# Renumbering of the pick_done, x1_ready and stored semaphores so that each starts with one credit, with the bias handshake folded into pick_done

A Trainium2 kernel in raw Bass, reviewed for correctness before it was run.

## The reference

~~~python
import numpy as np
import jax
import jax.numpy as jnp
def _softmax(x, axis=-1):
    return jax.nn.softmax(x, axis=axis)
def _gelu(x):
    return jax.nn.gelu(x, approximate=True)
def _silu(x):
    return jax.nn.silu(x)
def _sigmoid(x):
    return jax.nn.sigmoid(x)
def _layernorm(x, axis=-1, eps=1e-05):
    m = jnp.mean(x, axis=axis, keepdims=True)
    v = jnp.var(x, axis=axis, keepdims=True)
    return (x - m) / jnp.sqrt(v + eps)
def _scatter_add(tgt, idx, src, axis=0):
    return tgt.at[idx].add(src)
def _segment_sum(src, seg, n):
    return jax.ops.segment_sum(src, seg, n)
kernel_name = 'mk_cond_resid_d2_seqx_r8_a53334'
def setup_inputs(seed: int=0):
    np.random.seed(seed)
    _w = jnp.asarray
    def _rec_inputs():
        import jax
        import jax.numpy as jnp
        _rk = jax.random.key(seed)
        x = 7.22e-05 + 1 * jax.random.normal(jax.random.fold_in(_rk, 1), (32, 32, 512), jnp.float32)
        _lenS = 32 - jax.random.randint(jax.random.fold_in(_rk, 7), (32,), 0, max(1, 32 // 4) + 1, jnp.int32)
        _lenS2 = 32 - jax.random.randint(jax.random.fold_in(_rk, 8), (32,), 0, max(1, 32 // 4) + 1, jnp.int32)
        condB_coeff = 0.00219231 + 0.0100837 * jax.random.normal(jax.random.fold_in(_rk, 11), (32,), jnp.float32)
        itok_B_0_15 = jax.random.randint(jax.random.fold_in(_rk, 13), (32,), 0, 16, jnp.int32)
        _validS = jnp.arange(32)[None, :] < _lenS[:, None]
        _validS2 = jnp.arange(32)[None, :] < _lenS2[:, None]
        _causal = jnp.tril(jnp.ones((32, 32), dtype=bool))
        mask_Bx4096x4096_ik1 = jnp.where(jnp.ones((32, 512, 512), dtype=bool), 1, 0).astype(jnp.int32)
        return (x, condB_coeff, itok_B_0_15, mask_Bx4096x4096_ik1)
    x, condB_coeff, itok_B_0_15, mask_Bx4096x4096_ik1 = _rec_inputs()
    def _L0_cond_setup():
        import jax, jax.numpy as jnp
        import numpy as np
        B, S, D_IN, D_OUT = (4, 64, 512, 512)
        key = jax.random.key(seed)
        k1, k2, k3, k4, k5 = jax.random.split(key, 5)
        hidden_states = jax.random.normal(k1, (B, S, D_IN), dtype=jnp.float32)
        W = jax.random.normal(k2, (D_OUT, D_IN), dtype=jnp.float32) * 0.02
        b = jax.random.normal(k3, (D_OUT,), dtype=jnp.float32) * 0.02
        coeff = jax.random.normal(k4, (B,), dtype=jnp.float32) * 0.01
        mask = jax.random.randint(k5, (B, D_IN, D_OUT), 0, 2, dtype=jnp.int32)
        return {'hidden_states': hidden_states, 'W': W, 'b': b, 'coeff': coeff, 'mask': mask}
    _L0_cond_all = _L0_cond_setup()
    _L0_cond_in = {k: v for k, v in _L0_cond_all.items() if k in ('W', 'b')}
    del _L0_cond_all
    def _L1_cond_setup():
        import jax, jax.numpy as jnp
        import numpy as np
        NUM_CONDITIONS = 16
        IN_CH = 32
        OUT_CH = 32
        B = 64
        T = 512
        key = jax.random.key(seed)
        k_x, k_w, k_c = jax.random.split(key, 3)
        x = jax.random.normal(k_x, (B, IN_CH, T), dtype=jnp.float32)
        bound = float(np.sqrt(6.0 / IN_CH))
        weights = jax.random.uniform(k_w, (NUM_CONDITIONS, IN_CH, OUT_CH), dtype=jnp.float32, minval=-bound, maxval=bound)
        condition = jax.random.randint(k_c, (B,), 0, NUM_CONDITIONS, dtype=jnp.int64)
        return {'x': x, 'weights': weights, 'condition': condition}
    _L1_cond_all = _L1_cond_setup()
    _L1_cond_in = {k: v for k, v in _L1_cond_all.items() if k in ('weights',)}
    del _L1_cond_all
    return {'x': x, 'condB_coeff': condB_coeff, 'itok_B_0_15': itok_B_0_15, 'mask_Bx4096x4096_ik1': mask_Bx4096x4096_ik1, 'L0_cond_W': _L0_cond_in['W'], 'L0_cond_b': _L0_cond_in['b'], 'L1_cond_weights': _L1_cond_in['weights']}
def reference(x, condB_coeff, itok_B_0_15, mask_Bx4096x4096_ik1, L0_cond_W, L0_cond_b, L1_cond_weights):
    import jax
    import jax.numpy as jnp
    def _L0_cond_ref(hidden_states, W, b, coeff, mask):
        import jax, jax.numpy as jnp
        import numpy as np
        B, S, D_IN, D_OUT = (4, 64, 512, 512)
        output = jnp.einsum('bsi,oi->bso', hidden_states, W) + b
        sign = (2 * mask - 1).astype(hidden_states.dtype)
        diff = jnp.einsum('bsi,bio->bso', hidden_states, sign)
        return output + diff * coeff[:, None, None]
    def _L1_cond_ref(x, weights, condition):
        import jax, jax.numpy as jnp
        import numpy as np
        NUM_CONDITIONS = 16
        IN_CH = 32
        OUT_CH = 32
        B = 64
        T = 512
        W = weights[condition]
        return jnp.einsum('bct,bcd->bdt', x, W)
    x = x + _L0_cond_ref(x, L0_cond_W, L0_cond_b, condB_coeff, mask_Bx4096x4096_ik1)
    x = x + _L1_cond_ref(x, L1_cond_weights, itok_B_0_15)
    return x
_drawn_inputs = setup_inputs
def setup_inputs(seed=0):
    import zlib
    import numpy as np
    out = dict(_drawn_inputs(seed))
    spreads = {}
    factors = {'L0_cond_b': 3.126}
    for name, (base, spread) in spreads.items():
        noise = np.random.default_rng([zlib.crc32(name.encode()), seed]).standard_normal(out[name].shape)
        drawn = base * np.exp(spread * noise) if base else spread * noise
        out[name] = jnp.asarray(drawn.astype(out[name].dtype))
    for name, factor in factors.items():
        out[name] = (out[name] * factor).astype(out[name].dtype)
    return out
~~~

## The kernel before

This version passed the check below.

~~~python
from contextlib import ExitStack
import concourse.bass as bass
from concourse import mybir
F32 = mybir.dt.float32
I32 = mybir.dt.int32
ALU = mybir.AluOpType
ACT = mybir.ActivationFunctionType
AX_X = mybir.AxisListType.X
P = 128
def cond_resid_kernel(
    nc: bass.Bass,
    x: bass.AP,
    coeff: bass.AP,
    cond: bass.AP,
    mask: bass.AP,
    W: bass.AP,
    bias: bass.AP,
    weights: bass.AP,
    out: bass.AP,
):
    B, S, D = x.shape
    NCOND, C, _ = weights.shape
    T = D // P
    BG = P // S
    G = B // BG
    CJ = P // C
    J = NCOND // CJ
    LAST = G - 1
    PIECES = [(0, D // 2), (D // 2, D // 4), (3 * D // 4, D // 4)]
    ACT_B = (0, 2)
    DVE_B = (1, 3)
    assert S == C and BG * S == P and T * P == D and G % 2 == 0 and J * CJ == NCOND
    x_v = x.rearrange("(g b) s d -> g (b s) d", b=BG)
    out_v = out.rearrange("(g b) s d -> g (b s) d", b=BG)
    mask_v = mask.rearrange("b (p t) o -> b p t o", t=T)
    w_v = W.rearrange("(q o) i -> o q i", o=P)
    cw_v = weights.rearrange("(j k) c d -> (k c) j d", j=J)
    with ExitStack() as ctx:
        def sb(name, shape, dt=F32):
            return ctx.enter_context(nc.sbuf_tensor(name, shape, dt))
        def pb(name, shape):
            return ctx.enter_context(nc.psum_tensor(name, shape, F32))
        def sem(name):
            return ctx.enter_context(nc.semaphore(name))
        raw = sb("raw", [P, 2 * BG, T, D], I32)
        sgn = sb("sgn", [P, 2 * BG, T, D])
        x_in = sb("x_in", [P, 2, D])
        xT = sb("xT", [P, 2, T, P])
        xsT = sb("xsT", [P, 2, T, P])
        xb = sb("xb", [P, D])
        x1 = sb("x1", [P, D])
        y = sb("y", [P, D])
        w_in = sb("w_in", [P, T, D])
        wT = sb("wT", [P, T, D])
        cw = sb("cw", [P, J, C])
        sel = sb("sel", [P, J, P])
        bd = sb("bd", [P, P])
        ident = sb("ident", [P, P])
        ident_c = sb("ident_c", [P, C])
        blocks = sb("blocks", [P, BG])
        ones = sb("ones", [1, P])
        bias_row = sb("bias_row", [1, D])
        bias_all = sb("bias_all", [P, D])
        coeff_all = sb("coeff_all", [P, B])
        cond_all = sb("cond_all", [P, B], I32)
        wrap = sb("wrap", [P, B])
        cond_f = sb("cond_f", [P, B])
        kq = sb("kq", [P, 1])
        hit = sb("hit", [P, J, B])
        acc = pb("acc", [P, D])
        trp = pb("trp", [P, T, P])
        pick = pb("pick", [P, D])
        mix = pb("mix", [P, D])
        side = [pb(f"side{n}", [P, D]) for n in range(4)]
        mask_landed = [sem(f"mask_landed{n}") for n in range(2 * BG)]
        piece_landed = [sem(f"piece_landed{n}") for n in range(len(PIECES))]
        x_landed = [sem("x_landed0"), sem("x_landed1")]
        w_landed = sem("w_landed")
        small_landed = sem("small_landed")
        cw_landed = sem("cw_landed")
        ident_zero = sem("ident_zero")
        ident_ready = sem("ident_ready")
        kq_ready = sem("kq_ready")
        ones_ready = sem("ones_ready")
        setup_step = sem("setup_step")
        tables_ready = sem("tables_ready")
        bias_spread = sem("bias_spread")
        bias_ready = sem("bias_ready")
        wT_done = sem("wT_done")
        wT_act = sem("wT_act")
        wT_dve = sem("wT_dve")
        xT_done = sem("xT_done")
        xT_ready = sem("xT_ready")
        xsT_ready = sem("xsT_ready")
        signs_act = sem("signs_act")
        signs_dve = sem("signs_dve")
        xb_ready = sem("xb_ready")
        sel_ready = sem("sel_ready")
        pick_done = sem("pick_done")
        bd_ready = sem("bd_ready")
        acc_done = sem("acc_done")
        x1_ready = sem("x1_ready")
        mix_done = sem("mix_done")
        y_ready = sem("y_ready")
        stored = sem("stored")
        block = ctx.enter_context(nc.Block())
        def piece(t, slots, lo, w):
            return t[:, slots, :, lo:lo + w]
        @block.sync
        def _(sp):
            def load_x(g, k):
                sp.dma_start(x_in[:, k, :], x_v[g, :, :]).then_inc(x_landed[k], 16)
            def load_mask(g, k, b):
                sp.dma_start(raw[:, BG * k + b, :, :], mask_v[BG * g + b, :, :, :])\
                  .then_inc(mask_landed[BG * k + b], 16)
            def free_x(g):
                sp.wait_ge(xT_done, g + 1)
                sp.wait_ge(xb_ready, g + 1)
            def free_slot(g, b):
                if b in ACT_B:
                    sp.wait_ge(signs_act, g * len(ACT_B) + ACT_B.index(b) + 1)
                else:
                    sp.wait_ge(signs_dve, g * len(DVE_B) + DVE_B.index(b) + 1)
            def store(g):
                sp.wait_ge(y_ready, g + 1)
                sp.dma_start(out_v[g, :, :], y[:, :]).then_inc(stored, 16)
            for g in range(2):
                load_x(g, g)
                for b in range(BG):
                    load_mask(g, g, b)
            def step(h, k):
                g = 2 * h + k
                free_x(g)
                load_x(g + 2, k)
                for b in range(BG):
                    free_slot(g, b)
                    load_mask(g + 2, k, b)
                store(g)
            with sp.Fori(0, (LAST - 3) // 2) as h:
                for k in range(2):
                    step(h, k)
            step((LAST - 3) // 2, 0)
            free_x(LAST - 2)
            load_x(LAST, 1)
            for n, (lo, w) in enumerate(PIECES):
                for b in range(BG):
                    if n == 0:
                        free_slot(LAST - 2, b)
                    sp.dma_start(raw[:, BG + b, :, lo:lo + w], mask_v[BG * LAST + b, :, :, lo:lo + w])\
                      .then_inc(piece_landed[n], 16)
            store(LAST - 2)
            store(LAST - 1)
            for n, (lo, w) in enumerate(PIECES):
                sp.wait_ge(y_ready, LAST + n + 1)
                sp.dma_start(out_v[LAST, :, lo:lo + w], y[:, lo:lo + w]).then_inc(stored, 16)
            sp.wait_ge(stored, 16 * (LAST + len(PIECES)))
        @block.gpsimd
        def _(pool):
            nc.gpsimd.memset(ident[:, :], 0.0).then_inc(ident_zero, 1)
            pool.wait_ge(ident_zero, 1)
            nc.gpsimd.affine_select(out=ident[:, :], in_=ident[:, :], compare_op=ALU.not_equal, fill=1.0,
                                    base=0, pattern=[[-1, P]], channel_multiplier=1).then_inc(ident_ready, 1)
            pool.wait_ge(tables_ready, 1)
            pool.wait_ge(bias_ready, 1)
            def step(h, k):
                g = 2 * h + k
                pool.wait_ge(pick_done, g)
                nc.gpsimd.tensor_tensor(
                    sel[:, :, :].rearrange("p j (b c) -> p j b c", b=BG),
                    ident_c[:, :].unsqueeze(1).unsqueeze(1).to_broadcast([P, J, BG, C]),
                    hit[:, :, bass.ds(BG * g, BG)].unsqueeze(3).to_broadcast([P, J, BG, C]),
                    ALU.mult).then_inc(sel_ready, 1)
                pool.wait_ge(x_landed[k], 16 * h + 16)
                pool.wait_ge(x1_ready, g)
                nc.gpsimd.tensor_tensor(xb[:, :], x_in[:, k, :], bias_all[:, :], ALU.add)\
                    .then_inc(xb_ready, 1)
            with pool.Fori(0, G // 2) as h:
                for k in range(2):
                    step(h, k)
        @block.scalar
        def _(act):
            act.dma_start(w_in[:, :, :], w_v).then_inc(w_landed, 16)
            act.dma_start(cond_all[:, :], cond.unsqueeze(0).to_broadcast([P, B])).then_inc(small_landed, 16)
            act.dma_start(coeff_all[:, :], coeff.unsqueeze(0).to_broadcast([P, B])).then_inc(small_landed, 16)
            act.dma_start(bias_row[:, :], bias.unsqueeze(0)).then_inc(small_landed, 16)
            act.dma_start(cw[:, :, :], cw_v).then_inc(cw_landed, 16)
            for t in range(0, T, 2):
                act.wait_ge(wT_done, t + 1)
                nc.scalar.activation(wT[:, t, :], side[t][:, :], ACT.Copy).then_inc(wT_act, 1)
            def copy_xT(h, k):
                act.wait_ge(xT_done, 2 * h + k + 1)
                nc.scalar.activation(xT[:, k, :, :], trp[:, :, :], ACT.Copy).then_inc(xT_ready, 1)
            def step(h, k):
                for b in ACT_B:
                    act.wait_ge(mask_landed[BG * k + b], 16 * h + 16)
                    nc.scalar.activation(sgn[:, BG * k + b, :, :], raw[:, BG * k + b, :, :], ACT.Copy,
                                         bias=-1.0, scale=2.0).then_inc(signs_act, 1)
                copy_xT(h + k, 1 - k)
            copy_xT(0, 0)
            with act.Fori(0, (LAST - 1) // 2) as h:
                for k in range(2):
                    step(h, k)
            step((LAST - 1) // 2, 0)
            for n, (lo, w) in enumerate(PIECES):
                act.wait_ge(piece_landed[n], 16 * BG)
                nc.scalar.activation(sgn[:, BG, :, lo:lo + w], raw[:, BG, :, lo:lo + w], ACT.Copy,
                                     bias=-1.0, scale=2.0).then_inc(signs_act, 1)
        @block.vector
        def _(dve):
            nc.vector.memset(ones[:, :], 1.0).then_inc(ones_ready, 1)
            for q in range(CJ):
                nc.vector.memset(kq[C * q:C * q + C, :], float(q)).then_inc(kq_ready, 1)
            dve.wait_ge(ident_ready, 1)
            nc.vector.tensor_reduce(ident_c[:, :], ident[:, :].rearrange("p (k c) -> p c k", c=C),
                                    AX_X, ALU.add).then_inc(setup_step, 1)
            nc.vector.tensor_reduce(blocks[:, :], ident[:, :].rearrange("p (k c) -> p k c", c=C),
                                    AX_X, ALU.add).then_inc(setup_step, 1)
            dve.wait_ge(small_landed, 48)
            nc.vector.tensor_scalar(wrap[:, :], cond_all[:, :], 0.0, float(NCOND), ALU.is_lt, ALU.mult)\
                .then_inc(setup_step, 1)
            dve.wait_ge(setup_step, 3)
            nc.vector.tensor_tensor(wrap[:, :], cond_all[:, :], wrap[:, :], ALU.add).then_inc(setup_step, 1)
            dve.wait_ge(setup_step, 4)
            nc.vector.tensor_scalar(cond_f[:, :], wrap[:, :], 0.0, float(NCOND - 1), ALU.max, ALU.min)\
                .then_inc(setup_step, 1)
            dve.wait_ge(setup_step, 5)
            dve.wait_ge(kq_ready, CJ)
            for j in range(J):
                nc.vector.tensor_scalar(hit[:, j, :], cond_f[:, :], kq[:, 0:1], float(CJ * j),
                                        ALU.subtract, ALU.is_equal).then_inc(setup_step, 1)
            dve.wait_ge(setup_step, 5 + J)
            dve.wait_ge(bias_spread, 1)
            nc.vector.tensor_copy(bias_all[:, :], pick[:, :]).then_inc(bias_ready, 1)
            nc.vector.nop().then_inc(tables_ready, 1)
            for t in range(1, T, 2):
                dve.wait_ge(wT_done, t + 1)
                nc.vector.tensor_copy(wT[:, t, :], side[t][:, :]).then_inc(wT_dve, 1)
            def scale_xT(h, k):
                g = 2 * h + k
                dve.wait_ge(xT_ready, g + 1)
                nc.vector.tensor_tensor(
                    xsT[:, k, :, :].rearrange("p t (b s) -> p t b s", b=BG),
                    xT[:, k, :, :].rearrange("p t (b s) -> p t b s", b=BG),
                    coeff_all[:, bass.ds(BG * g, BG)].unsqueeze(1).unsqueeze(3).to_broadcast([P, T, BG, S]),
                    ALU.mult).then_inc(xsT_ready, 1)
            def build_bd(g):
                dve.wait_ge(pick_done, g + 1)
                nc.vector.tensor_tensor(
                    bd[:, :].rearrange("p (b d) -> p b d", b=BG),
                    pick[:, 0:C].unsqueeze(1).to_broadcast([P, BG, C]),
                    blocks[:, :].unsqueeze(2).to_broadcast([P, BG, C]),
                    ALU.mult).then_inc(bd_ready, 1)
            def step(h, k):
                g = 2 * h + k
                for b in DVE_B:
                    dve.wait_ge(mask_landed[BG * k + b], 16 * h + 16)
                    nc.vector.tensor_scalar(sgn[:, BG * k + b, :, :], raw[:, BG * k + b, :, :], 2.0, -1.0,
                                            ALU.mult, ALU.add).then_inc(signs_dve, 1)
                build_bd(g)
                scale_xT(h + k, 1 - k)
                dve.wait_ge(xb_ready, g + 1)
                dve.wait_ge(acc_done, g + 1)
                nc.vector.tensor_tensor(x1[:, :], acc[:, :], xb[:, :], ALU.add).then_inc(x1_ready, 1)
                dve.wait_ge(mix_done, g + 1)
                dve.wait_ge(stored, 16 * g)
                nc.vector.tensor_tensor(y[:, :], mix[:, :], x1[:, :], ALU.add).then_inc(y_ready, 1)
            scale_xT(0, 0)
            with dve.Fori(0, (LAST - 1) // 2) as h:
                for k in range(2):
                    step(h, k)
            step((LAST - 1) // 2, 0)
            build_bd(LAST)
            dve.wait_ge(xb_ready, G)
            dve.wait_ge(stored, 16 * LAST)
            for n, (lo, w) in enumerate(PIECES):
                dve.wait_ge(piece_landed[n], 16 * BG)
                nc.vector.tensor_scalar(sgn[:, BG + 1:2 * BG, :, lo:lo + w], raw[:, BG + 1:2 * BG, :, lo:lo + w],
                                        2.0, -1.0, ALU.mult, ALU.add).then_inc(signs_dve, 1)
                dve.wait_ge(acc_done, LAST + n + 1)
                nc.vector.tensor_tensor(x1[:, lo:lo + w], side[n][:, 0:w], xb[:, lo:lo + w], ALU.add)\
                    .then_inc(x1_ready, 1)
                dve.wait_ge(mix_done, LAST + n + 1)
                nc.vector.tensor_tensor(y[:, lo:lo + w], mix[:, lo:lo + w], x1[:, lo:lo + w], ALU.add)\
                    .then_inc(y_ready, 1)
        @block.tensor
        def _(pe):
            pe.wait_ge(small_landed, 48)
            pe.wait_ge(ones_ready, 1)
            nc.tensor.matmul(pick[:, :], ones[:, :], bias_row[:, :], start=True, stop=True)\
                .then_inc(bias_spread, 1)
            pe.wait_ge(ident_ready, 1)
            pe.wait_ge(w_landed, 16)
            for t in range(T):
                for q in range(T):
                    last = nc.tensor.transpose(side[t][:, q * P:q * P + P],
                                               w_in[:, q, :].rearrange("p (i t) -> p t i", t=T)[:, t, :],
                                               ident[:, :])
                last.then_inc(wT_done, 1)
            def transpose_x(h, k):
                pe.wait_ge(x_landed[k], 16 * h + 16)
                for t in range(T):
                    last = nc.tensor.transpose(trp[:, t, :],
                                               x_in[:, k, :].rearrange("p (i t) -> p t i", t=T)[:, t, :],
                                               ident[:, :])
                last.then_inc(xT_done, 1)
            def gather(g):
                pe.wait_ge(sel_ready, g + 1)
                for j in range(J):
                    last = nc.tensor.matmul(pick[:, 0:C], sel[:, j, :], cw[:, j, :],
                                            start=(j == 0), stop=(j == J - 1))
                last.then_inc(pick_done, 1)
            def linear(k, bank, lo, w):
                for t in range(T):
                    nc.tensor.matmul(bank[:, 0:w], xT[:, k, t, :], wT[:, t, lo:lo + w],
                                     start=(t == 0), stop=False)
            def signed(k, bank, lo, w):
                for t in range(T):
                    for b in range(BG):
                        last = nc.tensor.matmul(bank[S * b:S * b + S, 0:w], xsT[:, k, t, S * b:S * b + S],
                                                sgn[:, BG * k + b, t, lo:lo + w],
                                                start=False, stop=(t == T - 1))
                last.then_inc(acc_done, 1)
            def step(h, k):
                g = 2 * h + k
                pe.wait_ge(xT_ready, g + 1)
                pe.wait_ge(xsT_ready, g + 1)
                linear(k, acc, 0, D)
                transpose_x(h + k, 1 - k)
                gather(g)
                pe.wait_ge(signs_act, len(ACT_B) * (g + 1))
                pe.wait_ge(signs_dve, len(DVE_B) * (g + 1))
                signed(k, acc, 0, D)
                pe.wait_ge(bd_ready, g + 1)
                pe.wait_ge(x1_ready, g + 1)
                nc.tensor.matmul(mix[:, :], bd[:, :], x1[:, :], start=True, stop=True).then_inc(mix_done, 1)
            transpose_x(0, 0)
            pe.wait_ge(cw_landed, 16)
            pe.wait_ge(wT_act, T // 2)
            pe.wait_ge(wT_dve, T // 2)
            with pe.Fori(0, (LAST - 1) // 2) as h:
                for k in range(2):
                    step(h, k)
            step((LAST - 1) // 2, 0)
            pe.wait_ge(xT_ready, G)
            pe.wait_ge(xsT_ready, G)
            for n, (lo, w) in enumerate(PIECES):
                linear(1, side[n], lo, w)
            gather(LAST)
            pe.wait_ge(bd_ready, G)
            for n, (lo, w) in enumerate(PIECES):
                pe.wait_ge(signs_act, len(ACT_B) * LAST + n + 1)
                pe.wait_ge(signs_dve, len(DVE_B) * LAST + n + 1)
                signed(1, side[n], lo, w)
                pe.wait_ge(x1_ready, LAST + n + 1)
                nc.tensor.matmul(mix[:, lo:lo + w], bd[:, :], x1[:, lo:lo + w], start=True, stop=True)\
                    .then_inc(mix_done, 1)
_INS = ["x", "condB_coeff", "itok_B_0_15", "mask_Bx4096x4096_ik1", "L0_cond_W", "L0_cond_b", "L1_cond_weights"]
def kernel(**inputs):
    import numpy as _np
    import concourse.bacc as _bacc
    from concourse import mybir as _mybir
    from concourse.bass_utils import run_bass_kernel_spmd as _run
    nc = _bacc.Bacc("TRN2", target_bir_lowering=False, num_devices=1)
    arrays, args = {}, []
    for name in _INS:
        a = _np.ascontiguousarray(inputs[name])
        arrays[f"in_{name}_dram"] = a
        args.append(nc.dram_tensor(f"in_{name}_dram", a.shape, _mybir.dt.from_np(a.dtype), kind="ExternalInput").ap())
    out = nc.dram_tensor("out_dram", inputs["x"].shape, _mybir.dt.float32, kind="ExternalOutput").ap()
    cond_resid_kernel(nc, *args, out)
    r = _run(nc, [arrays], core_ids=[0])
    return r.results[0]["out_dram"]
~~~

## The change

Some of the loop waits on `pick_done`, `x1_ready` and `stored` used thresholds that were zero on the first trip. The change gives each of these semaphores one credit before the loop, so that every threshold is positive and many of them match values the loop already needs (`g + 1`, `g + 2`). The bias broadcast matmul now supplies the credit of `pick_done`, which removes the semaphore `bias_spread`. Two `nop` instructions at the head of the vector program supply the credits of `x1_ready` and `stored`, and every later wait moves up by one unit.

~~~diff
--- before.py
+++ after.py
@@ -83,9 +83,8 @@
         kq_ready = sem("kq_ready")
         ones_ready = sem("ones_ready")
         setup_step = sem("setup_step")
         tables_ready = sem("tables_ready")
-        bias_spread = sem("bias_spread")
         bias_ready = sem("bias_ready")
         wT_done = sem("wT_done")
         wT_act = sem("wT_act")
         wT_dve = sem("wT_dve")
@@ -152,9 +151,9 @@
             store(LAST - 1)
             for n, (lo, w) in enumerate(PIECES):
                 sp.wait_ge(y_ready, LAST + n + 1)
                 sp.dma_start(out_v[LAST, :, lo:lo + w], y[:, lo:lo + w]).then_inc(stored, 16)
-            sp.wait_ge(stored, 16 * (LAST + len(PIECES)))
+            sp.wait_ge(stored, 16 * (1 + LAST + len(PIECES)))
         @block.gpsimd
         def _(pool):
             nc.gpsimd.memset(ident[:, :], 0.0).then_inc(ident_zero, 1)
             pool.wait_ge(ident_zero, 1)
@@ -163,16 +162,16 @@
             pool.wait_ge(tables_ready, 1)
             pool.wait_ge(bias_ready, 1)
             def step(h, k):
                 g = 2 * h + k
-                pool.wait_ge(pick_done, g)
+                pool.wait_ge(pick_done, g + 1)
                 nc.gpsimd.tensor_tensor(
                     sel[:, :, :].rearrange("p j (b c) -> p j b c", b=BG),
                     ident_c[:, :].unsqueeze(1).unsqueeze(1).to_broadcast([P, J, BG, C]),
                     hit[:, :, bass.ds(BG * g, BG)].unsqueeze(3).to_broadcast([P, J, BG, C]),
                     ALU.mult).then_inc(sel_ready, 1)
                 pool.wait_ge(x_landed[k], 16 * h + 16)
-                pool.wait_ge(x1_ready, g)
+                pool.wait_ge(x1_ready, g + 1)
                 nc.gpsimd.tensor_tensor(xb[:, :], x_in[:, k, :], bias_all[:, :], ALU.add)\
                     .then_inc(xb_ready, 1)
             with pool.Fori(0, G // 2) as h:
                 for k in range(2):
@@ -206,8 +205,10 @@
                 nc.scalar.activation(sgn[:, BG, :, lo:lo + w], raw[:, BG, :, lo:lo + w], ACT.Copy,
                                      bias=-1.0, scale=2.0).then_inc(signs_act, 1)
         @block.vector
         def _(dve):
+            nc.vector.nop().then_inc(x1_ready, 1)
+            nc.vector.nop().then_inc(stored, 16)
             nc.vector.memset(ones[:, :], 1.0).then_inc(ones_ready, 1)
             for q in range(CJ):
                 nc.vector.memset(kq[C * q:C * q + C, :], float(q)).then_inc(kq_ready, 1)
             dve.wait_ge(ident_ready, 1)
@@ -228,9 +229,9 @@
             for j in range(J):
                 nc.vector.tensor_scalar(hit[:, j, :], cond_f[:, :], kq[:, 0:1], float(CJ * j),
                                         ALU.subtract, ALU.is_equal).then_inc(setup_step, 1)
             dve.wait_ge(setup_step, 5 + J)
-            dve.wait_ge(bias_spread, 1)
+            dve.wait_ge(pick_done, 1)
             nc.vector.tensor_copy(bias_all[:, :], pick[:, :]).then_inc(bias_ready, 1)
             nc.vector.nop().then_inc(tables_ready, 1)
             for t in range(1, T, 2):
                 dve.wait_ge(wT_done, t + 1)
@@ -243,9 +244,9 @@
                     xT[:, k, :, :].rearrange("p t (b s) -> p t b s", b=BG),
                     coeff_all[:, bass.ds(BG * g, BG)].unsqueeze(1).unsqueeze(3).to_broadcast([P, T, BG, S]),
                     ALU.mult).then_inc(xsT_ready, 1)
             def build_bd(g):
-                dve.wait_ge(pick_done, g + 1)
+                dve.wait_ge(pick_done, g + 2)
                 nc.vector.tensor_tensor(
                     bd[:, :].rearrange("p (b d) -> p b d", b=BG),
                     pick[:, 0:C].unsqueeze(1).to_broadcast([P, BG, C]),
                     blocks[:, :].unsqueeze(2).to_broadcast([P, BG, C]),
@@ -261,18 +262,18 @@
                 dve.wait_ge(xb_ready, g + 1)
                 dve.wait_ge(acc_done, g + 1)
                 nc.vector.tensor_tensor(x1[:, :], acc[:, :], xb[:, :], ALU.add).then_inc(x1_ready, 1)
                 dve.wait_ge(mix_done, g + 1)
-                dve.wait_ge(stored, 16 * g)
+                dve.wait_ge(stored, 16 * g + 16)
                 nc.vector.tensor_tensor(y[:, :], mix[:, :], x1[:, :], ALU.add).then_inc(y_ready, 1)
             scale_xT(0, 0)
             with dve.Fori(0, (LAST - 1) // 2) as h:
                 for k in range(2):
                     step(h, k)
             step((LAST - 1) // 2, 0)
             build_bd(LAST)
             dve.wait_ge(xb_ready, G)
-            dve.wait_ge(stored, 16 * LAST)
+            dve.wait_ge(stored, 16 * LAST + 16)
             for n, (lo, w) in enumerate(PIECES):
                 dve.wait_ge(piece_landed[n], 16 * BG)
                 nc.vector.tensor_scalar(sgn[:, BG + 1:2 * BG, :, lo:lo + w], raw[:, BG + 1:2 * BG, :, lo:lo + w],
                                         2.0, -1.0, ALU.mult, ALU.add).then_inc(signs_dve, 1)
@@ -286,9 +287,9 @@
         def _(pe):
             pe.wait_ge(small_landed, 48)
             pe.wait_ge(ones_ready, 1)
             nc.tensor.matmul(pick[:, :], ones[:, :], bias_row[:, :], start=True, stop=True)\
-                .then_inc(bias_spread, 1)
+                .then_inc(pick_done, 1)
             pe.wait_ge(ident_ready, 1)
             pe.wait_ge(w_landed, 16)
             for t in range(T):
                 for q in range(T):
@@ -330,9 +331,9 @@
                 pe.wait_ge(signs_act, len(ACT_B) * (g + 1))
                 pe.wait_ge(signs_dve, len(DVE_B) * (g + 1))
                 signed(k, acc, 0, D)
                 pe.wait_ge(bd_ready, g + 1)
-                pe.wait_ge(x1_ready, g + 1)
+                pe.wait_ge(x1_ready, g + 2)
                 nc.tensor.matmul(mix[:, :], bd[:, :], x1[:, :], start=True, stop=True).then_inc(mix_done, 1)
             transpose_x(0, 0)
             pe.wait_ge(cw_landed, 16)
             pe.wait_ge(wT_act, T // 2)
@@ -350,9 +351,9 @@
             for n, (lo, w) in enumerate(PIECES):
                 pe.wait_ge(signs_act, len(ACT_B) * LAST + n + 1)
                 pe.wait_ge(signs_dve, len(DVE_B) * LAST + n + 1)
                 signed(1, side[n], lo, w)
-                pe.wait_ge(x1_ready, LAST + n + 1)
+                pe.wait_ge(x1_ready, LAST + n + 2)
                 nc.tensor.matmul(mix[:, lo:lo + w], bd[:, :], x1[:, lo:lo + w], start=True, stop=True)\
                     .then_inc(mix_done, 1)
 _INS = ["x", "condB_coeff", "itok_B_0_15", "mask_Bx4096x4096_ik1", "L0_cond_W", "L0_cond_b", "L1_cond_weights"]
 def kernel(**inputs):
~~~

## The check

The check is the build for the chip, then a run in the instruction-level simulator with its race detector on. The run must end, and the outputs must be finite and agree with the reference within bounds. The ways it can end:

A. it passes
B. a data race: two accesses to the same memory (SBUF, PSUM or DRAM) that nothing orders, a PSUM bank conflict among them
C. a semaphore race: a wait that different increments can meet, or an increment or clear that is not ordered with a wait and can change what the wait sees
D. deadlock or hang: instructions wait on each other for ever, whether the build finds the cycle, the simulator stops, or the run times out
E. NaN or inf turns up in an output or on the way
F. wrong values: finite, but they differ from the reference by more than the check allows
G. a read of memory that was never written or still holds another tile's data, or an access out of bounds
H. the build refuses the kernel: no space, an operand or instruction that the hardware rules do not allow, or a check of the builder such as low-precision accumulation
I. the chip stops the program with an error

## The review, before the run

The sizes are BG = 4, G = 8, LAST = 7, T = J = CJ = 4, with three pieces at the end. Data movement, shapes, dtypes and arithmetic are unchanged, so the risk lies in counts, ordering and legality.

**`stored`.** This is the place that deserves the least trust. `nc.vector.nop().then_inc(stored, 16)` puts an engine increment of 16 on a semaphore that SP's output DMAs also raise. The Trainium skill (DMA: Bandwidth & Descriptors) advises dedicating a semaphore to DMA and having it at 0 at first DMA use, and this change departs from that. A builder or simulator that enforced the advice would refuse it.

On order it is sound. DVE waits `stored >= 16 * g + 16`, which is 16 at g = 0, and only the nop can meet it. That wait precedes y(0), and store(0) waits on `y_ready` from y(0), so nop and DMA increments never overlap. For g = 6 the threshold is 112, which is 16 + 6·16. Before the pieces it is 128, which is 16 + 7·16. The final SP wait is 16·(1+7+3) = 176, which is one nop plus ten stores. store(g) cannot be issued before y(g), and y(g) waits for store(g-1), so no two loop stores share the count in flight. The three piece stores may overlap, but only the total is waited for.

**`pick_done`.** PE makes every increment: the bias matmul makes it 1 and gather(g) makes it g+2.
- Bias copy: DVE waits for 1. gather(0) cannot raise it earlier, because it needs `sel_ready`, and Pool first waits on `bias_ready`, which the copy raises. This also protects `pick` from being overwritten before the copy.
- Pool: `wait_ge(pick_done, g + 1)` means gather(g-1) has finished with `sel`. At g = 7 it needs 8 and has 1 + 7.
- `build_bd(g)`: the wait is g+2, exactly gather(g). gather(g+1) comes after PE's `bd_ready >= g + 1`, so `pick` is not overwritten while it is read. For LAST the wait is 9 = 1 + 8.

**`x1_ready`.** DVE makes every increment: the nop makes it 1 and x1(g) makes it g+2.
- Pool waits g+1 before rewriting `xb`, so x1(g-1) has read it. At g = 0 only the nop can satisfy this, since x1(0) needs `xb_ready`, which Pool raises after its wait. At g = 7 the threshold is 8 = 1 + 7.
- PE waits g+2 before the mix matmul. x1(g+1) needs a later `acc_done` from PE, so no later increment can meet the wait.
- For piece n the count is 8 + n + 1 = LAST + n + 2, which matches the changed wait. The next piece's x1 needs PE's next `acc_done`.

A nop increments without waiting for earlier engine work. Here that is harmless: both nops lead the DVE program and announce only that `xb` and `y` are initially free. The older `tables_ready` nop is already guarded by `wait_ge(setup_step, 5 + J)`.

**Completeness.** All uses of `bias_spread` are gone: declaration, DVE wait and PE increment. Every wait on the three shifted semaphores moved, in the loops, the peeled step, the pieces and the final SP wait. `x1` and `mix` keep their `mix_done` and `x1_ready` protection.

**Deadlock.** The first-trip thresholds are met by two unconditional nops and by a matmul that needs only `small_landed` and `ones_ready`. Neither of those depends on Pool or on the loop. No new cycle appears.

**Memory and numerics.** PSUM banks, start flags, slots of `raw` and `sgn`, and the first write of each tile are as in the version that passed. No read moves ahead of its write.

What remains open is whether a compute-side increment of 16, and mixed writers on `stored`, are accepted. The accesses are fully ordered, and nothing shown makes that advice a build rule.

A 78%, B 2%, C 7%, D 3%, E 0%, F 1%, G 1%, H 7%, I 1%.

Forecast: A.

## The result

The version passed the check.

## Which parts matter

Each of these was run through the same check:

- the change without its part at lines 167 to 174 (from `pool.wait_ge(pick_done, g)`) of the kernel before: failed with a data race ("RaceCondition: Single-core race (core 0) / WRITE(sel) without proper synchronization with prior op WRITE(sel) which is Pool instruction #9, but this WRITE is only synchronized with Pool instructions through #7. / Prior Instruction I-239 :  PL TensorTensor out=[dt.float32@sel_set:[[512, 128], [1, 512]]] in=[dt.float32@ident_c_set:[[32, 128], [0, 4], [0, 4], [1, 32]], dt.float32@hit_set:R[Pool_tmp_244][[128, 128], [32, 4], [1, 4], [0, 32]]] op=AluOpType.mult  update:S[sel_ready]++1")
- the change without its part at lines 247 to 265 (from `dve.wait_ge(pick_done, g + 1)`) of the kernel before: failed with a data race ("PsumBankConflict: PSUM bank conflict (core 0): PE WRITE(pick) and the earlier DVE READ(pick) both use PSUM bank 2, partitions 0-31, and nothing orders them: the earlier instruction is DVE instruction #21 and engine PE is only synchronized with DVE instructions through #18. Two engines may not access one 2048-byte PSUM bank within the same 32-partition quadrant at the same time, reads included and whether or not their bytes overlap (here partitions 0-127 on DVE and 0-127 on PE): the bank is one single-ported RAM per partition and the hardware does not arb")

## Why

The version passes because each of the three semaphores gained exactly one credit and every wait on it moved by one unit. The two part-out runs show two partial shifts that fail.

**`pick_done`, read by DVE.** PE raises it to 1 with the bias matmul and to g+2 with gather(g). `dve.wait_ge(pick_done, g + 2)` in `build_bd` is therefore met only by gather(g). The next gather comes after PE's `pe.wait_ge(bd_ready, g + 1)`, so `pick` stays untouched while DVE reads it.

The run without lines 247 to 265 restores `g + 1` there. At g = 0 the bias matmul alone meets that wait, so `build_bd(0)` may read `pick` while gather(0) writes it. The message fits, counting DVE compute instructions without nops:
- `ones` and four `kq` memsets are 1 to 5, and the two reduces 6 and 7.
- `wrap`, `wrap` and `cond_f` are 8 to 10, and four `hit` writes 11 to 14.
- The bias copy is 15, two `wT` copies 16 and 17, and `scale_xT(0, 0)` 18.
- Two sign conversions are 19 and 20, and `build_bd(0)` is 21.

The tool names "DVE instruction #21" as the read and says PE is synchronized "only ... through #18". That is the point PE reached by `pe.wait_ge(xsT_ready, g + 1)`. That part also holds the loop's `stored` wait, about which the message says nothing.

**`pick_done`, read by Pool.** `pool.wait_ge(pick_done, g + 1)` is met by gather(g-1), which waited for `sel_ready` to reach g. Through it Pool knows that sel(g-1) was written and read.

With the old `g`, gather(g-2), or at g = 1 the bias matmul, is enough, and neither vouches for sel(g-1). The run without lines 167 to 174 reports a "WRITE(sel)" against an earlier "WRITE(sel)", Pool #9 against synchronization through #7. The write caught is sel(1), whose old wait for 1 is met by the bias matmul. The part also holds the `x1_ready` wait for `xb`, which the message does not mention.

**`x1_ready`.** DVE's nop gives 1 and x1(g) gives g+2. Pool's `g + 1` protects `xb` until x1(g-1) has read it. PE's `pe.wait_ge(x1_ready, g + 2)` makes mix(g) follow x1(g). With the old `g + 1` there, x1(g-1), or the nop at g = 0, would satisfy it and the matmul could read `x1` too early (not run).

Without the nop, Pool's `pool.wait_ge(x1_ready, g + 1)` stands before xb(0), and DVE's `dve.wait_ge(xb_ready, g + 1)` stands before x1(0). Pool would wait for DVE's x1(0) and DVE for Pool's xb(0), for ever (not run).

**`stored`.** The nop gives 16 and each store 16 more. `dve.wait_ge(stored, 16 * g + 16)` is met by store(g-1), and store(g) waits for `y_ready` from y(g), so loop stores never share the count in flight. The last wait is 16·(1+7+3) = 176, one nop and ten stores. The old 160 would let SP finish with one store's worth of increments outstanding (not run). The passing run shows that the build and simulator accept a vector nop's increment of 16 on a semaphore that DMAs also raise.

No run isolates the `stored` shifts, either nop, the PE waits, Pool's `x1_ready` wait or the bias rename. Those rest on the counts above.

## On a chip

The Trainium skill (DMA: Bandwidth & Descriptors) tells authors to dedicate a semaphore to DMA and says it must be 0 at its first DMA use, while `stored` is raised by a vector nop and stands at 16 when the first store is issued. The code orders the nop before every store through `y_ready`, but no chip run is shown.

## The review in hindsight

The forecast was right. The deciding step was fixing, for each semaphore, which instruction produces each value, as in "the bias matmul makes it 1 and gather(g) makes it g+2", and then checking every wait against it. The lines on `build_bd(g)` ("the wait is g+2, exactly gather(g)") and on Pool's `g + 1` name the very dependencies that the two part-out runs break.

Its "place that deserves the least trust", the mixed writers on `stored`, proved acceptable to the build and simulator. Raising that doubt was reasonable, since it rested on stated advice and was priced at 7% for H.

A small omission is that it never said what an unshifted wait would admit. The runs, read with the counts, show that an unshifted `build_bd` lets the bias credit stand in for gather(0), and an unshifted Pool wait is met one gather early.

## What to carry to other kernels

When a semaphore is given a starting credit, list which instruction produces each value and move every wait on it, in loops, peeled steps and the final wait. In the two runs a wait left at its old threshold still proceeded, and the simulator reported a data race or PSUM bank conflict on the buffer it guarded. Check the first trip separately, because there the credit itself can satisfy a wait meant for real work.
